# A change to a kernel

A Trainium2 kernel in raw Bass. Each change is traced through the code before it is run; then its result is given, and at the end why.

## The inputs

From the reference program:

~~~python
kernel_name = 'mk_conv_preact_d4_conv_nchw128_4a3cc7'
~~~

The reference program's inputs, by name, type and shape:

~~~text
x: float32 [8, 128, 64, 64]
L0_conv_conv_w: float32 [64, 64, 3, 3]
L0_conv_conv_b: float32 [64]
L0_conv_expand_w: float32 [64, 128]
L0_conv_concat_w: float32 [128, 64]
L0_conv_concat_b: float32 [64]
L0_conv_ln_g: float32 [64]
L0_conv_ln_b: float32 [64]
L0_conv_in_w: float32 [64, 256]
L0_conv_in_b: float32 [256]
L0_conv_conv1d_w: float32 [3, 128]
L0_conv_conv1d_b: float32 [128]
L0_conv_xproj_w: float32 [128, 36]
L0_conv_dt_w: float32 [4, 128]
L0_conv_dt_b: float32 [128]
L0_conv_A_log: float32 [128, 16]
L0_conv_D_ssm: float32 [128]
L0_conv_out_w: float32 [128, 64]
L0_conv_out_b: float32 [64]
L1_conv_w_down: float32 [128, 128, 9]
L1_conv_w_up: float32 [128, 128, 9]
L1_conv_w_right: float32 [128, 128, 9]
L1_conv_w_left: float32 [128, 128, 9]
L2_conv_w1: float32 [128, 128, 5, 1]
L2_conv_w3: float32 [128, 1, 3, 1]
L2_conv_w4: float32 [128, 3, 1, 8]
L3_conv_offset_w: float32 [27, 128, 3, 3]
L3_conv_offset_b: float32 [27]
L3_conv_dcn_w: float32 [128, 128, 3, 3]
L3_conv_dcn_b: float32 [128]
L3_conv_gamma: float32 [128]
L3_conv_beta: float32 [128]
~~~

## The kernel

This version passes the check below. Parts that the changes do not touch are left out, as marked.

~~~python
from contextlib import ExitStack
import concourse.bass as bass
import numpy as np
from concourse import mybir
F32 = mybir.dt.float32
F32R = mybir.dt.float32r
U32 = mybir.dt.uint32
ALU = mybir.AluOpType
ACT = mybir.ActivationFunctionType
AX_X = mybir.AxisListType.X
P = 128
B, H, W = 8, 64, 64
HW = H * W
CH = 512
NCH = HW // CH
ROWS = CH // W
HALF = 64
NS = 16
PADH, PADW = 3, 2
HP, WP = H + 2 * PADH, W + 2 * PADW
TAPS = 9
# ... lines 22 to 24 left out
def after(eng, sem, k, lag=0):
# ... lines 26 to 29 left out
    ident = np.eye(P, dtype=np.float32)
    group_mean = np.kron(np.eye(P // 4), np.full((4, 4), 0.25)).astype(np.float32)
    mean64 = np.zeros((P, P), np.float32)
    mean64[:HALF, :] = 1.0 / HALF
    centre = np.zeros((P, P), np.float32)
    for half in (0, HALF):
        centre[:HALF, half:half + HALF] = np.eye(HALF) - 1.0 / HALF
    pick = np.zeros((P, 32), np.float32)
    for k in range(64):
        pick[k, k % 32] = 1.0
    small = np.concatenate([ident, group_mean, mean64, centre, pick], axis=1)
    p = np.arange(P)
    base = np.zeros((P, 2, NCH, TAPS, 4), np.float32)
    for t in range(HW // P):
        for k in range(TAPS):
            base[:, 0, t // 4, k, t % 4] = 2 * t + p // W + k // 3
            base[:, 1, t // 4, k, t % 4] = p % W + k % 3
    return small, base.reshape(P, -1)
def group_norm_scales(nc, ctx_outer, G, summed=False):
    with ExitStack() as ctx:
        tag = G.tag
        mv = ctx.enter_context(nc.sbuf_tensor(f"gn_mv{tag}", [P, B, 2], F32))
        moments = ctx.enter_context(nc.sbuf_tensor(f"gn_moments{tag}", [P, 2, B], F32))
        mean = ctx.enter_context(nc.sbuf_tensor(f"gn_mean{tag}", [P, 2, B], F32))
        var = ctx.enter_context(nc.sbuf_tensor(f"gn_var{tag}", [P, B], F32))
        ps = ctx.enter_context(nc.psum_tensor(f"gn_ps{tag}", [P, 2, B], F32))
        (s_step, s_ps, s_std), done = G.gn_sems, G.gn_done
        S = done * (B + 8)
        G.gn_done += 1
        with nc.Block() as block:
            @block.vector
            def _(dve):
                if summed:
                    for half in (4, 2, 1):
                        if half < 4:
                            dve.wait_ge(s_step, S + 3 - half)
                        x = G.sums[:].rearrange("p b a c -> p (b a) c")
                        nc.vector.tensor_tensor(x[:, :, 0:half], x[:, :, 0:half], x[:, :, half:2 * half], ALU.add).then_inc(s_step, 1)
                    dve.wait_ge(s_step, S + 3)
                    nc.vector.tensor_scalar(moments[:].rearrange("p a b -> p b a"), G.sums[:, :, :, 0], 1.0 / HW, None,
                                            ALU.mult).then_inc(s_step, B)
                else:
                    for b in range(B):
                        nc.vector.bn_aggr(mv[:, b, :], G.stats[:, b, :, :].rearrange("p c s -> p (c s)")).then_inc(s_step, 1)
                    dve.wait_ge(s_step, S + B)
                    nc.vector.tensor_copy(moments[:, 0, :], mv[:, :, 0]).then_inc(s_step, 1)
                    nc.vector.tensor_tensor(var[:], mv[:, :, 0], mv[:, :, 0], ALU.mult).then_inc(s_step, 1)
                    dve.wait_ge(s_step, S + B + 2)
                    nc.vector.tensor_tensor(moments[:, 1, :], mv[:, :, 1], var[:], ALU.add).then_inc(s_step, 1)
                dve.wait_ge(s_ps, done + 1)
                nc.vector.tensor_copy(mean[:], ps[:]).then_inc(s_step, 1)
                dve.wait_ge(s_step, S + B + 4)
                nc.vector.tensor_tensor(var[:], mean[:, 0, :], mean[:, 0, :], ALU.mult).then_inc(s_step, 1)
                dve.wait_ge(s_step, S + B + 5)
                nc.vector.tensor_tensor(mean[:, 1, :], mean[:, 1, :], var[:], ALU.subtract).then_inc(s_step, 1)
                dve.wait_ge(s_std, done + 1)
                nc.vector.reciprocal(G.rstd[:], mv[:, :, 0]).then_inc(s_step, 1)
                dve.wait_ge(s_step, S + B + 7)
                nc.vector.scalar_tensor_tensor(G.shift[:], mean[:, 0, :], -1.0, G.rstd[:], ALU.mult, ALU.mult).then_inc(s_step, 1)
                dve.wait_ge(s_step, S + B + 8)
            @block.tensor
            def _(pe):
                pe.wait_ge(s_step, S + B + 3)
                nc.tensor.matmul(ps[:].rearrange("p a b -> p (a b)"), G.group_mean, moments[:].rearrange("p a b -> p (a b)"),
                                 start=True, stop=True).then_inc(s_ps, 1)
            @block.scalar
            def _(act):
                act.wait_ge(s_step, S + B + 6)
                nc.scalar.activation(mv[:, :, 0], mean[:, 1, :], ACT.Sqrt, bias=G.eps5[:, 0:1]).then_inc(s_std, 1)
def layer1(nc, G, outer, x1_dram):
    NG, NI, PAD, LINES = 2, G.NI, 1, H - 1
    HALFWAY = H // 2
    MID = TAPS // 2
    INSIDE = [(k, max(0, MID - k) // 2 * 2, W - max(0, k - MID) // 2 * 2) for k in (MID, *range(MID), *range(MID + 1, TAPS))]
    with ExitStack() as ctx:
        def sb(name, shape, dt=F32):
            return ctx.enter_context(nc.sbuf_tensor(name, shape, dt))
        def sem(name):
            return ctx.enter_context(nc.semaphore(name))
        weights2 = Layer2Weights(nc, G, outer, ctx)
        raw = sb("prop_raw", [P, TAPS * P])
        w_hi = sb("prop_w_hi", [P, 2, TAPS * P], F32R)
        w_lo = sb("prop_w_lo", [P, 2, TAPS * P], F32R)
        parts = [sb(f"prop_parts{s}", [P, 2, NI, W + 2 * PAD], F32R) for s in range(NG)]
        hi = [t[:, 0, :, :] for t in parts]
        lo = [t[:, 1, :, :] for t in parts]
        zero = sb("prop_zero", [P, NI, PAD])
        ps = [ctx.enter_context(nc.psum_tensor(f"prop_ps{s}", [P, 2, NI, W], F32)) for s in range(NG)]
        sums = [sb("prop_sum", [P, NI, W])] * NG
        s_zero, s_edge = sem("p_zero"), sem("p_edges_zero")
        s_late = sem("p_second_halves_landed")
        s_norm = [sem(f"p_S_normed{s}") for s in range(NG)]
        s_raw, s_whi, s_wlo = sem("p_raw_landed"), sem("p_w_hi"), sem("p_w_lo")
        s_conv = [sem(f"p_conv{s}") for s in range(NG)]
        s_sum = [sem(f"p_sum{s}") for s in range(NG)]
        s_new = [sem(f"p_new{s}") for s in range(NG)]
        s_hi = [sem(f"p_hi{s}") for s in range(NG)]
        s_lo = [sem(f"p_lo{s}") for s in range(NG)]
        s_added = sem("p_first_x1_added")
        XV = G.X[:].rearrange("p b (h w) -> p b h w", h=H)
        first_x1 = G.ring[:, 0:HW // (4 * P), :].rearrange("p r e -> p (r e)").rearrange("p (h w) -> p h w", h=H)
        names = ["w_down", "w_up", "w_right", "w_left"]
        def line(d, s, t):
            idx = t if d % 2 == 0 else t * -1 + (H - 1)
            if d < 2:
                return XV[:, NI * s:NI * s + NI, idx, :]
            return XV[:, NI * s:NI * s + NI, :, idx]
        with nc.Block() as block:
            @block.sync
            def _(sp):
                sp.dma_start(raw[:], G.d[names[0]]).then_inc(s_raw, 16)
                for b in range(NI, B):
                    sp.dma_start(G.X[:, b, 0:HALFWAY * W], x1_dram[:, b * HW:b * HW + HALFWAY * W]).then_inc(G.x_landed[b], 16)
                for b in range(G.KEEP, B):
                    sp.dma_start(G.X[:, b, HALFWAY * W:HW], x1_dram[:, b * HW + HALFWAY * W:(b + 1) * HW]).then_inc(s_late, 16)
                weights2.load(sp)
                sp.dma_start(first_x1[:].rearrange("p h w -> p (h w)"), x1_dram[:, 0:HW]).then_inc(G.first_x1_landed, 16)
                for d in range(1, 4):
                    sp.wait_ge(s_wlo, d)
                    sp.dma_start(raw[:], G.d[names[d]]).then_inc(s_raw, 16)
            @block.gpsimd
            def _(pool):
                pool.memset(zero[:].rearrange("p a b -> p (a b)"), 0.0).then_inc(s_zero, 1)
                for d in range(4):
                    pool.wait_ge(s_whi, d + 1)
                    pool.tensor_tensor(w_lo[:, d % 2, :], raw[:], w_hi[:, d % 2, :].bitcast(F32), ALU.subtract).then_inc(s_wlo, 1)
                clear = G.ring[0:W + 1, HW // (4 * P):, :]
                pool.memset(clear.rearrange("p r e -> p (r e)"), 0.0).then_inc(s_zero, 1)
                weights2.make(pool)
                pool.wait_ge(s_zero, 2)
                for x0 in range(0, W + 1, clear.shape[1]):
                    n = min(clear.shape[1], W + 1 - x0)
                    pool.dma_start(G.table[1, :, x0:x0 + n, :], clear[:, 0:n, :]).then_inc(G.table_cleared, 16)
            @block.scalar
            def _(act):
                act.wait_ge(s_zero, 1)
                for line_part in hi + lo:
                    for side in (0, PAD + W):
                        act.activation(line_part[:, :, side:side + PAD], zero[:], ACT.Copy).then_inc(s_edge, 1)
                def split(d):
                    if d >= 2:
                        for s in range(NG):
                            act.wait_ge(s_conv[s], LINES * (d - 1))
                    act.wait_ge(s_raw, 16 * (d + 1))
                    act.activation(w_hi[:, d % 2, :], raw[:], ACT.Copy).then_inc(s_whi, 1)
                def round_line(d, t, s):
                    act.activation(hi[s][:, :, PAD:PAD + W], line(d, s, t), ACT.Copy).then_inc(s_hi[s], 1)
                def normalise(s, first, n):
                    for b in range(NI * s, NI * s + NI):
                        x = XV[:, b, bass.ds(first, n), :].rearrange("p h w -> p (h w)")
                        act.activation(x, x, ACT.Identity, bias=G.shift[:, b:b + 1],
                                       scale=G.rstd[:, b:b + 1]).then_inc(s_norm[s], 1)
                def first_sweep():
                    for s in range(NG):
                        for b in range(NI * s, NI * s + NI):
                            act.wait_ge(G.x_landed[b], 32)
                        normalise(s, 0, 2)
                        act.wait_ge(s_norm[s], NI)
                        round_line(0, 0, s)
                        if s == 0:
                            split(0)
                    for first, last in ((1, HALFWAY - 1), (HALFWAY - 1, LINES)):
                        if first > 1:
                            act.wait_ge(s_late, 16 * (B - G.KEEP))
                            split(1)
                        with act.Fori(first, last) as t:
                            for s in range(NG):
                                normalise(s, t + 1, 1)
                                act.wait_ge(s_new[s], t)
                                round_line(0, t, s)
                    for s in range(NG):
                        act.wait_ge(s_new[s], LINES)
                        round_line(0, LINES, s)
                first_sweep()
                for d in range(1, 4):
                    for s in range(NG):
                        act.wait_ge(s_new[s], LINES * d)
                        act.wait_ge(s_lo[s], H * d)
                        round_line(d, 0, s)
                    if d + 1 < 4:
                        split(d + 1)
                    with act.Fori(1, H) as t:
                        for s in range(NG):
                            act.wait_ge(s_new[s], t + LINES * d)
                            round_line(d, t, s)
            @block.tensor
            def _(pe):
                pe.wait_ge(s_edge, 8)
                for d in range(4):
                    pe.wait_ge(s_wlo, d + 1)
                    with pe.Fori(1, H) as t:
                        for s in range(NG):
                            pe.wait_ge(s_hi[s], t + H * d)
                            for k, a, b in INSIDE:
                                pe.matmul(ps[s][:, 1, :, a:b], w_lo[:, d % 2, k * P:(k + 1) * P],
                                          hi[s][:, :, PAD + a + k - MID:PAD + b + k - MID],
                                          start=(k == MID), stop=False, skip_group_check=True)
                            pe.wait_ge(s_lo[s], t + H * d)
                            for k, a, b in INSIDE:
                                mm = pe.matmul(ps[s][:, :, :, a:b], w_hi[:, d % 2, k * P:(k + 1) * P],
                                               parts[s][:, :, :, PAD + a + k - MID:PAD + b + k - MID],
                                               start=False, stop=(k == TAPS - 1), skip_group_check=True)
                            mm.then_inc(s_conv[s], 1)
            @block.vector
            def _(dve):
                def rest_of_line(d, t, s):
                    dve.wait_ge(s_hi[s], t + (1 + H * d))
                    dve.tensor_tensor(lo[s][:, :, PAD:PAD + W], line(d, s, t), hi[s][:, :, PAD:PAD + W].bitcast(F32),
                                      ALU.subtract).then_inc(s_lo[s], 1)
                def add_first_x1(t):
                    dve.wait_ge(s_lo[0], t + (1 + H * 3))
                    x = line(3, 0, t)[:, 0, :]
                    dve.tensor_tensor(x, x, first_x1[:, :, t * -1 + (H - 1)], ALU.add).then_inc(s_added, 1)
                for d in range(4):
                    for s in range(NG):
                        rest_of_line(d, 0, s)
                    if d == 3:
                        dve.wait_ge(G.first_x1_landed, 16)
                    with dve.Fori(1, H) as t:
                        for s in range(NG):
                            dve.wait_ge(s_conv[s], t + LINES * d)
                            dve.tensor_copy(sums[s][:], ps[s][:, 1, :, :]).then_inc(s_sum[s], 1)
                            dve.wait_ge(s_sum[s], 2 * t + (2 * LINES * d - 1))
                            dve.tensor_tensor(sums[s][:], ps[s][:, 0, :, :], sums[s][:], ALU.add).then_inc(s_sum[s], 1)
                            dve.wait_ge(s_sum[s], 2 * t + 2 * LINES * d)
                            dve.scalar_tensor_tensor(line(d, s, t), sums[s][:], 0.0, line(d, s, t), ALU.max,
                                                     ALU.add).then_inc(s_new[s], 1)
                            rest_of_line(d, t, s)
                            if s == 0 and d == 3:
                                add_first_x1(t - 1)
                for s in range(NG):
                    dve.wait_ge(s_lo[s], 4 * H)
                add_first_x1(H - 1)
                dve.wait_ge(s_added, H)
class Layer2Weights:
    def __init__(self, nc, G, outer, ctx):
        def sb(where, name, shape):
            return where.enter_context(nc.sbuf_tensor(name, shape, F32))
        self.G = G
        G.w7, G.edge, G.w4 = sb(outer, "l2_w7", [P, K7, P]), sb(outer, "l2_edge", [P, 4, P]), sb(outer, "l2_w4", [P, GT, P])
        self.w1, self.w3 = sb(ctx, "l2_w1", [P, K1, P]), sb(ctx, "l2_w3", [P, K3, P])
        self.w4g, self.tmp = sb(ctx, "l2_w4g", [P, GT, 8]), sb(ctx, "l2_tmp", [P, P])
        self.landed = ctx.enter_context(nc.semaphore("c_weights_landed"))
        self.made = ctx.enter_context(nc.semaphore("c_weights_made"))
    def load(self, sp):
        d = self.G.d
        sp.dma_start(self.w1[:], d["l2_w1"]).then_inc(self.landed, 16)
        sp.dma_start(self.w3[:].rearrange("p a o -> p (a o)"), d["l2_w3"].to_broadcast([P, K3 * P])).then_inc(self.landed, 16)
        sp.dma_start(self.w4g[:], d["l2_w4"]).then_inc(self.landed, 16)
    def make(self, pool):
        w7, edge, w4, w1, w3, tmp = self.G.w7, self.G.edge, self.G.w4, self.w1, self.w3, self.tmp
        pool.wait_ge(self.landed, 48)
        n = 0
        def done(ins):
            nonlocal n
            n += 1
            ins.then_inc(self.made, 1)
            pool.wait_ge(self.made, n)
        for j in range(K7):
            first = True
            for a in range(K3):
                if 0 <= j - a < K1:
                    dst = w7[:, j, :] if first else tmp[:]
                    done(pool.tensor_tensor(dst, w1[:, j - a, :], w3[:, a, :], ALU.mult))
                    if not first:
                        done(pool.tensor_tensor(w7[:, j, :], w7[:, j, :], tmp[:], ALU.add))
                    first = False
        for e, (a, b1) in enumerate([(0, 3), (0, 4), (2, 0), (2, 1)]):
            done(pool.tensor_tensor(tmp[:], w1[:, b1, :], w3[:, a, :], ALU.mult))
            done(pool.tensor_scalar(edge[:, e, :], tmp[:], -1.0, None, ALU.mult))
        for k in range(GT):
            done(pool.tensor_copy(w4[:, k, :].rearrange("p (r g) -> p r g", g=8),
                                  self.w4g[:, k:k + 1, :].to_broadcast([P, P // 8, 8])))
def load_images_and_weights(nc, G, T, x_dram, clear):
    with ExitStack() as ctx:
        def sb(name, shape, dt=F32):
            return ctx.enter_context(nc.sbuf_tensor(name, shape, dt))
        expand = sb("w_expand", [P, HALF])
        concat = sb("w_concat", [P, HALF])
        folded = sb("w_folded", [P, P])
        in_raw = sb("w_in_raw", [P, 2 * P])
        cols = sb("w_cols", [P, 16])
        xproj = sb("w_xproj", [P, 36])
        inw = sb("w_inw", [P, P])
        c1row = sb("w_c1row", [P, 3 * P])
        xdt = sb("w_xdt", [4, P])
        dtw = sb("w_dtw", [4, P])
        ps = ctx.enter_context(nc.psum_tensor("w_ps", [P, 8, P], F32))
        s_zero, s_ld, s_mm, s_v, s_hw, s_st = [ctx.enter_context(nc.semaphore(f"w0_{n}"))
                                               for n in ("zero", "landed", "products", "made", "halves_landed", "stats")]
        s_exp = ctx.enter_context(nc.semaphore("w0_exponential"))
        concat_b, ln_g, ln_b, out_b, d_ssm = (cols[:, k:k + 1] for k in range(5))
        c1w = cols[:, 5:8]
        with nc.Block() as block:
            @block.gpsimd
            def _(pool):
                for t in (T.pairs, T.low, T.direct, folded, in_raw, cols, T.bc, T.out, T.fin_b, T.dt_b):
                    flat = t[:] if len(t.shape) == 2 else t[:].rearrange("p a b -> p (a b)")
                    pool.memset(flat, 0.0).then_inc(s_zero, 1)
                pool.memset(T.one[:], 1.0).then_inc(s_zero, 1)
                pool.memset(T.minus[:], -1.0).then_inc(s_zero, 1)
                pool.memset(T.zero[:], 0.0).then_inc(s_zero, 1)
                for flat in clear:
                    pool.memset(flat, 0.0).then_inc(s_zero, 1)
                pool.wait_ge(s_zero, 13 + len(clear))
            @block.sync
            def _(sp):
                sp.dma_start(G.small[:], G.d["small"]).then_inc(s_ld, 16)
                for b in range(4):
# ... lines 339 to 359 left out
            def _(pe):
                pe.wait_ge(s_ld, 1000)
                pe.matmul(ps[0:HALF, 0, 0:HALF], concat[:], expand[:], start=True, stop=True).then_inc(s_mm, 1)
                pe.matmul(ps[0:HALF, 4, 0:HALF], expand[:], concat[:], start=True, stop=True).then_inc(s_mm, 1)
                pe.wait_ge(s_v, 2)
                pe.matmul(ps[:, 0, :], folded[:], G.centre, start=True, stop=True).then_inc(s_mm, 1)
                pe.matmul(ps[:, 4, 0:1], G.centre, concat_b, start=True, stop=True).then_inc(s_mm, 1)
                pe.wait_ge(s_v, 4)
                pe.matmul(ps[:, 0, :], xdt[:], dtw[:], start=True, stop=True).then_inc(s_mm, 1)
                for h in range(2):
                    pe.matmul(ps[:, 4, h:h + 1], in_raw[:, h * P:(h + 1) * P], ln_b, start=True, stop=True).then_inc(s_mm, 1)
# ... lines 371 to 375 left out
            def _(dve):
# ... lines 377 to 385 left out
                dve.tensor_copy(folded[0:HALF, 0:HALF], ps[0:HALF, 0, 0:HALF]).then_inc(s_v, 1)
                dve.tensor_copy(T.direct[0:HALF, 0:HALF], ps[0:HALF, 4, 0:HALF]).then_inc(s_v, 1)
                dve.wait_ge(s_mm, 4)
                dve.tensor_copy(T.centred[:], ps[:, 0, :]).then_inc(s_v, 1)
                dve.tensor_copy(T.centred_b[:], ps[:, 4, 0:1]).then_inc(s_v, 1)
                dve.wait_ge(s_mm, 7)
                dve.tensor_copy(T.dt[:], ps[:, 0, :]).then_inc(s_v, 1)
                dve.tensor_tensor(T.in_b[:], T.in_b[:], ps[:, 4, 0:2], ALU.add).then_inc(s_v, 1)
# ... lines 394 to 422 left out
def layer0(nc, G, x_dram, x1_dram, c_dram):
# ... lines 424 to 428 left out
    with ExitStack() as ctx:
        def sb(name, shape, dt=F32):
            return ctx.enter_context(nc.sbuf_tensor(name, shape, dt))
# ... lines 432 to 469 left out
        pf = [ctx.enter_context(nc.psum_tensor(f"m_pf{i}", [P, CH], F32)) for i in range(2)]
        pB = ctx.enter_context(nc.psum_tensor("m_pB", [P, NB, CH], F32))
        pY = ctx.enter_context(nc.psum_tensor("m_pY", [P, CH], F32))
        pO = ctx.enter_context(nc.psum_tensor("m_pO", [P, CH], F32))
# ... lines 474 to 477 left out
        def sem(name):
            q = ctx.enter_context(nc.semaphore("m_" + name))
# ... lines 480 to 486 left out
        s.B, s.dA, s.U, s.S, s.HC, s.sum = (sem(n) for n in ("B", "dA", "U", "S", "HC", "sum"))
# ... lines 488 to 491 left out
        s.C = [ctx.enter_context(nc.semaphore(f"m_C_landed{q}")) for q in range(4)]
        s.xa = [ctx.enter_context(nc.semaphore(f"m_xa_landed{i}")) for i in range(2)]
        s.xbl = [ctx.enter_context(nc.semaphore(f"m_xb_landed{i}")) for i in range(2)]
        s.res = [ctx.enter_context(nc.semaphore(f"m_res_landed{i}")) for i in range(2)]
        s.stored = ctx.enter_context(nc.semaphore("m_stored"))
        s.passed = ctx.enter_context(nc.semaphore("m_waits_passed"))
# ... lines 498 to 507 left out
        def front_pe(g, b, c, what):
# ... lines 509 to 517 left out
            if what in ("tap 0", "tap 1", "tap 2"):
# ... lines 519 to 524 left out
                mm = pe.matmul(pf[0][:], T.scan_in[rows, j, :], un[rows, par, j:j + CH], start=(j == 0), stop=(j == 2))
                if j == 2:
                    mm.then_inc(s.cv, 1)
# ... lines 528 to 648 left out
        def program(eng, at, chunk, front, finish, before=lambda: None):
            def parts(n, one_ahead, two_ahead):
# ... lines 651 to 654 left out
            def image(b, last):
# ... lines 656 to 659 left out
                for c in range(NCH):
                    prev = place(c - 1) if c else (b * NCH - 1, b - 1, NCH - 1) if last else None
                    chunk(b * NCH + c, b, c, prev, lambda n: parts(n, place(c + 1), place(c + 2)))
            for n in range(NS):
                parts(n, None, (0, 0, 0))
            for n in range(NS):
                parts(n, (0, 0, 0), (1, 0, 1))
# ... lines 667 to 671 left out
        with nc.Block() as block:
            @block.sync
            def _(sp):
# ... lines 675 to 752 left out
                for b in range(KEEP, G.NI):
# ... lines 754 to 809 left out
            def _(act):
# ... lines 811 to 824 left out
                def statistics(g, b, c):
# ... lines 826 to 828 left out
                    act.activation(fin[:], x, ACT.Copy, accum_out=G.sums[:, bass.ds(b, 1), 0, c:c + 1].rearrange("p o c -> p (o c)")).then_inc(s.squares, 1)
                    after(act, s.squares, 2 * g)
                    apart(act, s.passed)
                    act.activation(fin[:], x, ACT.Square,
                                   accum_out=G.sums[:, bass.ds(b, 1), 1, c:c + 1].rearrange("p o c -> p (o c)")).then_inc(s.squares, 1)
# ... lines 834 to 900 left out
def layers2_and_3(nc, G, x1_dram, x3_dram, out):
    E = W + 1
    NT = CH // P
    NG = TAPS * NT
    DEEP = 3
    BEHIND = 2
    RING, ring = DEEP * NT, G.ring
# ... lines 908 to 911 left out
    QUAD, QUADS = 32, P // 32
# ... lines 913 to 949 left out
    with ExitStack() as ctx:
        def sb(name, shape, dt=F32):
            return ctx.enter_context(nc.sbuf_tensor(name, shape, dt))
        def sem(name):
            return ctx.enter_context(nc.semaphore(name))
        table = G.table
        base = sb("d_base", [P, 2, NCH, NG])
# ... lines 957 to 962 left out
        with ExitStack() as ctx2:
            def sb2(name, shape, dt=F32):
                return ctx2.enter_context(nc.sbuf_tensor(name, shape, dt))
            def bank(name, shape):
                return ctx2.enter_context(nc.psum_tensor(name, shape, F32))
# ... lines 968 to 979 left out
            mask = sb2("d_mask", [P, NG])
            V, F, T1 = (sb2(f"d_{n}", [P, 2, NG]) for n in ("V", "F", "T1"))
            I = sb2("d_I", [P, 2, NG], mybir.dt.int32)
            WT = sb2("d_WT", [P, 2, 2, NG])
            J = sb2("d_J", [P, NG])
            tb = sb2("d_table_base", [P, 1])
            IDX = sb2("d_idx", [P, NCH, NG], U32)
            W4 = sb2("d_w4", [P, NCH, NG * 4])
            idx_now = sb2("d_idx_now", [P, 2, NG], U32)
            w_now = sb2("d_w_now", [P, 2, NG * 4])
# ... lines 990 to 1018 left out
            def table_tile(s, m):
                if s.sampling or m % TILES < 2:
                    return tT[:, m % 2, :]
                return samp[:, m % 2, :]
            def table_bank(s, m):
                return ps_b if s.sampling or m % 2 == 0 else ps_s[0]
            s_wnow, s_inow, s_r0, s_st = sem("d_w_now"), sem("d_idx_now"), sem("d_corner0"), sem("d_stats")
            s_passed, s_passed_dve, s_passed_act = (sem(f"d_waits_passed{n}") for n in ("", "_dve", "_act"))
            s_land = [sem(f"d_tap_landed{i}") for i in range(DEEP)]
            s_tb = sem("d_table_base_set")
            XV = G.X[:].rearrange("p b (h w) -> p b h w", h=H)
            XF = G.X[:].rearrange("p b f -> p (b f)")
            SF = G.stats[:].rearrange("p b c s -> p (b c) s")
            SI = G.stats[:].rearrange("p b c s -> p b (c s)")
            class Pass:
                def __init__(self, p, sampling=True, preparing=True, first=False, adding=True):
                    self.p, self.sampling, self.preparing, self.first = p, sampling, preparing, first
                    self.adding = preparing and adding
                    self.q = p + 1
                def ahead(self, at, n):
                    if self.preparing and n in at:
                        return self.q, at[n]
                    if self.sampling and n + ALL in at:
                        return self.p, at[n + ALL]
                    return None
            def passes(eng, image, end=lambda: None):
                image(Pass(-1, sampling=False))
                image(Pass(0, first=True))
                with eng.Fori(1, B - 2) as p:
                    image(Pass(p))
                image(Pass(B - 2, adding=False))
                image(Pass(B - 1, preparing=False))
                end()
            with nc.Block() as block:
                @block.sync
                def _(sp):
                    def load_x1(q, i):
                        gA = NCH * q + i
                        after(sp, s_add, gA, 1)
                        apart(sp, s_passed)
                        sp.dma_start(x1[:], x1_dram[:, bass.ds(CH * gA, CH)]).then_inc(s_x1, 16)
                    for s in credited:
                        sp.sem_inc(s, CREDIT)
                    sp.sem_inc(s_add, NCH)
                    for dst, n in ((base[:].rearrange("p a c k -> p (a c k)"), "base"), (off_w[:], "off_w"),
                                   (off_b[:], "off_b"), (dcn_w[:], "dcn_w"), (vecs[:, 0:1], "dcn_b"),
                                   (vecs[:, 1:2], "gamma"), (vecs[:, 2:3], "beta")):
                        sp.dma_start(dst, G.d[n]).then_inc(s_const, 16)
                    sp.wait_ge(s_zero, 4)
                    sp.wait_ge(G.table_cleared, 16 * NCLEAR)
                    for a in range(2):
                        sp.dma_start(table[a, H, W:E, P:4 * P], xn[0:1, 0, 0:3 * P]).then_inc(s_border, 16)
                    sp.wait_ge(s_const, 16 * 7)
                    def image(s):
                        if not s.preparing:
                            return
                        q = s.q
                        after(sp, s_x, NCH * q + (NCH - 1))
                        apart(sp, s_passed)
                        sp.dma_start(x3_dram[q] if isinstance(q, int) else
                                     x3_dram[bass.ds(q, 1)].rearrange("o p f -> p (o f)"),
                                     G.X[:, q, :]).then_inc(s_x3, 16)
                        if s.adding:
                            load_x1(q + 1, 0)
                        flat = table[q % 2].rearrange("y x e -> (y x) e")
                        for m in range(ROUNDS):
                            if s.adding and m in X1_LOAD:
                                load_x1(q + 1, X1_LOAD[m])
                            after(sp, s_tT, ROUNDS * q + m)
                            apart(sp, s_passed)
                            sp.dma_start(flat[P * m:P * (m + 1), :], table_tile(s, m)).then_inc(s_tab[m % TILES], 16)
                        sp.dma_start(flat[E * E - 1:E * E, 0:P], table_tile(s, ROUNDS - 1)[P - 1:P, P:2 * P]).then_inc(s_tab[(ROUNDS - 1) % TILES], 16)
                    passes(sp, image)
                    for i in range(TILES):
                        sp.wait_ge(s_tab[i], 16 * IMAGE_STORES[i] * B)
                    sp.wait_ge(s_border, 32)
                    sp.wait_ge(s_x3, 16 * B)
                @block.gpsimd
                def _(pool):
                    pool.memset(xn2[:].rearrange("p a h w -> p (a h w)"), 0.0).then_inc(s_zero, 1)
                    pool.memset(zero[:], 0.0).then_inc(s_zero, 1)
                    pool.memset(xn[:].rearrange("p a f -> p (a f)"), 0.0).then_inc(s_zero, 1)
                    pool.memset(tb[:], 0.0).then_inc(s_zero, 1)
                    flat = table.rearrange("a y x e -> (a y x) e")
                    def image(s):
                        if not s.sampling:
                            return
                        if s.first:
                            pool.wait_ge(s_border, 32)
                            pool.wait_ge(G.table_cleared, 16 * NCLEAR)
                        for i in range(TILES):
                            pool.wait_ge(s_tab[i], 16 * IMAGE_STORES[i] * s.p + 16 * IMAGE_STORES[i])
                            apart(pool, s_passed)
                        for c in range(NCH):
                            gG = NCH * s.p + c
                            pool.wait_ge(s_inow, gG + 1)
                            apart(pool, s_passed)
                            for k in range(TAPS):
                                after(pool, s_mix, TAPS * gG + k, DEEP)
                                apart(pool, s_passed)
                                for m in range(NT * k, NT * k + NT):
                                    pool.indirect_dma_start(
                                        out=ring[:, m % RING, :], out_offset=None, in_=flat,
                                        in_offset=bass.IndirectOffsetOnAxis(ap=idx_now[:, c % 2, m:m + 1], axis=0),
                                    ).then_inc(s_land[k % DEEP], 16)
                    passes(pool, image)
                @block.scalar
                def _(act):
                    act.wait_ge(s_zero, 4)
                    def rows(dst, ready, p, c, above, below, side, scale, bias):
                        top, bottom = c == 0, c == NCH - 1
                        for r, k in ((0, above if top else 0), (above + ROWS, below if bottom else 0)):
                            if k:
                                act.activation(dst[:, r:r + k, :], zero[:, 0:k * dst.shape[2]].rearrange("p (h w) -> p h w", h=k),
                                               ACT.Copy)
                        lo = above if top else 0
                        n = above + ROWS + below - lo - (below if bottom else 0)
                        first = ROWS * c + lo - above
                        apart(act, s_passed_act)
                        act.activation(dst[:, lo:lo + n, side:side + W], XV[:, p, first:first + n, :],
                                       ACT.Identity, bias=bias, scale=scale).then_inc(ready, 1)
                    def keep_samples(gG, k):
                        after(act, s_turn, TAPS * gG + k)
                        after(act, s_dcn, TAPS * gG + k, 3)
                        act.activation(samp[:, k % 3, :], ps_s[k % 3][:].rearrange("p t c -> p (t c)"),
                                       ACT.Copy).then_inc(s_samp, 1)
                    def keep_output(gG):
                        act.wait_ge(s_dcn, TAPS * gG + (TAPS + CREDIT))
                        apart(act, s_passed_act)
                        act.activation(XF[:, bass.ds(CH * gG, CH)], ps_out[:], ACT.Identity,
                                       bias=vecs[:, 0:1]).then_inc(s_out, 1)
                    def sample(s, c, k):
                        gG = NCH * s.p + c
                        if k == 0:
                            act.wait_ge(s_wnow, gG + 1)
                            if c == 0:
                                act.wait_ge(s_x3, 16 * s.p + 16)
                        act.wait_ge(s_land[k % DEEP], 16 * NT * (TAPS // DEEP) * gG + 16 * NT * (k // DEEP + 1))
                        after(act, s_turn, TAPS * gG + k, 3)
                        for t in range(NT):
                            m = NT * k + t
                            r0 = act.activation(R[:, k % 3, t, :], ring[:, m % RING, 0:P], ACT.Copy,
                                                scale=w_now[:, c % 2, 4 * m:4 * m + 1])
                        r0.then_inc(s_r0, 1)
                        if k >= BEHIND:
                            keep_samples(gG, k - BEHIND)
                        elif not (s.first and c == 0):
                            keep_samples(gG - 1, k - BEHIND + TAPS)
                        if k == BEHIND and not (s.first and c == 0):
                            keep_output(gG - 1)
                    def deviation(q, which):
                        after(act, s_gn, GN * (2 * q + which) + 8)
                        act.activation(t3[:, 1:2], t3[:, 0:1], ACT.Sqrt, bias=G.eps5[:, 0:1]).then_inc(s_sd, 1)
                    def prepare(s, n):
                        if s.preparing:
                            q = s.q
                            if n in L_ROWS:
                                i = L_ROWS[n]
                                after(act, s_t3, NCH * q + i, 2)
                                if i == 0:
                                    after(act, s_gn, GN * 2 * q + (GN - 1))
                                rows(xn2[:, i % 2, :, :], s_xn2, q, i, PADH, PADH, PADW, norms[:, 0, 0:1], norms[:, 0, 1:2])
                            if n in L_GATE:
                                gL = NCH * q + L_GATE[n]
                                after(act, s_t4, gL)
                                after(act, s_x, gL, 1)
                                act.activation(gate[:], ps_b[:].rearrange("p t c -> p (t c)"), ACT.Copy).then_inc(s_gate, 1)
# ... lines 1186 to 1233 left out
                def _(pe):
# ... lines 1235 to 1240 left out
                    def gate_tap(q, i, k):
# ... lines 1242 to 1247 left out
                        mm = pe.matmul(ps_b[:].rearrange("p t (h w) -> p (t h) w", w=W), w4[:, k, :],
                                       xn2[:, i % 2, PADH:PADH + ROWS, 2 * k:2 * k + W], start=(k == 0), stop=(k == GT - 1))
                        if k == GT - 1:
                            mm.then_inc(s_t4, 1)
                    def column_tap(q, i, j):
# ... lines 1253 to 1265 left out
                        mm = pe.matmul(o3, w7[:, j, :], xn2[:, i % 2, j:j + ROWS, PADW:PADW + W],
                                       start=(j == 0), stop=(j == K7 - 1), skip_group_check=True)
                        if j == K7 - 1:
                            mm.then_inc(s_t3, 1)
# ... lines 1270 to 1281 left out
                    def offset_tap(q, i, tap):
# ... lines 1283 to 1291 left out
                        mm = pe.matmul(ps_a[QUAD * quad:QUAD * (quad + 1), :], off_w[:, tap, :],
                                       xn[:, i % 2, at:at + ROWS * E].rearrange("p (h w) -> p h w", w=E)[:, :, 0:W],
                                       start=(tap < QUADS), stop=(tap + QUADS >= TAPS))
                        if tap == TAPS - 1:
                            mm.then_inc(s_conv, 1)
# ... lines 1297 to 1351 left out
                def _(dve):
# ... lines 1353 to 1407 left out
                    def indices(q, i, first, last):
# ... lines 1409 to 1429 left out
                        do(11, lambda: dve.tensor_tensor(WT[:, 0, :, :], WT[:, 0, :, :],
                                                         mask[:].unsqueeze(1).to_broadcast([P, 2, NG]), ALU.mult))
                        do(12, lambda: dve.tensor_tensor(
                            W4[:, i, :].rearrange("p (n y x) -> p n y x", y=2, x=2),
                            WT[:, 0, :, :].rearrange("p y n -> p n y").unsqueeze(3).to_broadcast([P, NG, 2, 2]),
                            WT[:, 1, :, :].rearrange("p x n -> p n x").unsqueeze(2).to_broadcast([P, NG, 2, 2]),
# ... lines 1436 to 1491 left out
                    def image(s):
# ... lines 1493 to 1496 left out
                        if s.sampling:
                            dve.wait_ge(s_acc, NG * NCH)
                            dve.sem_inc(s_acc, -NG * NCH)
# ... lines 1500 to 1559 left out
def build_program(nc, d, out):
# ... lines 1561 to 1566 left out
    with ExitStack() as ctx:
        def sb(name, shape, dt=F32):
            return ctx.enter_context(nc.sbuf_tensor(name, shape, dt))
        G.X = sb("X", [P, B, HW])
        G.stats = sb("stats", [P, B, NCH, 6])
        G.sums = sb("sums", [P, B, 2, NCH])
# ... lines 1573 to 1581 left out
        G.gn_sems = [ctx.enter_context(nc.semaphore(n)) for n in ("gn_step", "gn_group_moments", "gn_std")]
        G.gn_done = 0
        G.KEEP, G.NI, G.RING = 2, 4, 12
        G.x_landed = [ctx.enter_context(nc.semaphore(f"x_landed{b}")) for b in range(B)]
        for n, stage in (("L0", lambda: layer0(nc, G, d["x"], x1, c_rows)), ("L1", lambda: layer1(nc, G, ctx, x1)),
                         ("L2", lambda: layers2_and_3(nc, G, x1, x3, out))):
            G.tag = n
            if n == "L1":
                G.ring = sb("d_ring", [P, G.RING, 4 * P])
                G.first_x1_landed = ctx.enter_context(nc.semaphore("first_x1_landed"))
                G.table_cleared = ctx.enter_context(nc.semaphore("second_table_cleared"))
                G.table = nc.dram_tensor("corner_table", (2, W + 1, W + 1, 4 * P), F32).ap()
# ... lines 1594 to 1646 left out
~~~

## The check

Each version is built for the chip and then run in the instruction-level simulator with its race detector on. The run must end, and the outputs must be finite and agree with the reference within bounds. A version can fail by a data race, a semaphore race, a deadlock, NaN or inf, wrong values, a read of memory that it has not written, or a refusal by the build. The simulator fills memory that was never written with NaN and refuses most reads of bytes that still belong to an earlier tile.

## Change 1, to the kernel above

~~~diff
--- before.py
+++ after.py
@@ -1099,7 +1099,7 @@
                     pool.memset(zero[:], 0.0).then_inc(s_zero, 1)
                     pool.memset(xn[:].rearrange("p a f -> p (a f)"), 0.0).then_inc(s_zero, 1)
                     pool.memset(tb[:], 0.0).then_inc(s_zero, 1)
-                    flat = table.rearrange("a y x e -> (a y x) e")
+                    flat = table.rearrange("a y x (u e) -> (a y x u) e", u=2)
                     def image(s):
                         if not s.sampling:
                             return
~~~

### Trace

1. The diff has one hunk. In the gpsimd block of `layers2_and_3`, `flat` changes from `"a y x e -> (a y x) e"` to `"a y x (u e) -> (a y x u) e"` with `u=2`. It touches the DRAM view used as `in_=flat` of the gather. No semaphore, slot, bank or buffer size is touched. The sync block's own `flat` is a different local name.

2. Shapes. `G.table` is `(2, W + 1, W + 1, 4 * P)` = (2, 65, 65, 512). The old view had 2·65·65 = 8450 rows of 512 floats. The new view has 16900 rows of 256 floats. `(u e)` splits 512 evenly and the memory is contiguous, so the rearrange itself is legal. Total elements are unchanged: 4,326,400.

3. How the index is used. The gather takes `IndirectOffsetOnAxis(ap=idx_now[:, c % 2, m:m + 1], axis=0)`, one index per partition, counted in rows of axis 0. The old byte address was idx·2048; the new one is idx·1024. The destination `ring[:, m % RING, :]` is still 512 floats, because `G.ring` is `[P, RING, 4 * P]`.

4. Are the indices doubled anywhere to match? The diff touches neither `indices` nor `tb` nor `idx_now`. The stores still place one pixel per 512-float row: `flat = table[q % 2].rearrange("y x e -> (y x) e")` and `flat[P * m:P * (m + 1), :]`. The index arithmetic is partly left out, but the earlier version passed with 512-float rows, so its indices name those rows.

5. Hand run. For idx 0 the address is 0 and the data is right. For idx 1 the gather should start at float 512; it starts at 256, the middle of row 0, so corner 0 receives corner 2 of pixel 0. For idx 2 it starts at float 512, which is row 1, not row 2. For idx 2112, in the middle, it starts at row 1056. For idx 4160 (y=64, x=0) it starts at row 2080, which is y=32, x=0. Only index 0 of the first table survives.

6. Could the transfer size be refused? The destination asks for 512 floats for one index while a source row is 256. The Trainium skill does not say how an indirect gather checks these sizes. If the length follows the destination, 512 contiguous floats are read from the halved address. If a check compares row lengths, the build stops. If only 256 floats landed, half of each ring slot would be old data. The printed lines do not decide this.

7. Bounds. The largest old index is 8449 at most; times 256 plus 512 is 2,163,456 floats, inside 4,326,400. No access leaves the table.

8. Never-written bytes? In the first sampling pass the addresses stay in the first half of table 0. Those rows are stored before `pool.wait_ge(s_tab[i], ...)` passes. Table 1 is zeroed across all 65 rows and columns by the `G.table[1, :, x0:x0 + n, :]` DMAs, and the pool waits on `G.table_cleared`. The data is finite, so no NaN is expected.

9. Ordering. Is a halved address possibly inside a table being rewritten? For p=1 the samples should lie in table 1. If the base is 4225 rows, the new start is 4225·256 floats, about row 2112 of table 0. In the same pass sync stores q=2 into `table[0]`, and the pool's waits cover only the stores of images up to p. So gather and store can overlap without an order. A detector that resolves run-time indices would report this.

10. Would the detector resolve them? The passing kernel gathers from the whole two-table view while sync writes the other table, so it cannot count the whole view as one racing read. It does clear all of table 1 before the first gather. Whether the run-time rows enter race tracking is not shown. The race thus remains possible, not certain.

11. Waits and counts. `s_land` still gets 16 per gather, NT gathers per tap. `act.wait_ge(s_land[k % DEEP], ...)` is met as before, so no hang follows.

12. Size of the error. `R` and the other corners are weighted sums of ring contents, then contracted with `dcn_w` into `keep_output`. Samples from y/2 rows away are unrelated activations for nearly all pixels, from image 0 on. This exceeds any tolerance.

13. Weighing. The wrong address is certain wherever the build accepts the view. A size refusal and a reported overlap from p=1 on are the rivals. The likeliest result is a completed run with finite but wrong samples.

Verdict before the run: it gives wrong values (chance of passing: 3 in 100).

### Result

The version failed with a data race.

~~~text
RaceCondition: Single-core race (core 0)
WRITE(corner_table) without proper synchronization with prior op READ(corner_table) that updates d_tap_landed2 to 2896, but this WRITE only waited on d_tap_landed2 >= 2880. Both are SDMA packets (numbered per (queue, engine) ring, over the whole run, in the order their producers registered them): prior is packet #565 on SWDGE queue 0 (qPoolDynamic) engine 1; current is packets on HWDGE queue of SP (qSPDynamicHW) engines 0,1,2,3,4,5,6,7,8,9,10,11,12,13,14,15 (#910 on engine 0): different DMA queues, and nothing but a waited semaphore orders packets across queues. Remedy: wait the earlier DMA's  [cut]
Prior Instruction I-13379 :  PL DMACopy out=[dt.float32@d_ring_set+4096:[[6144, 128], [1, 512]]] in=[dt.float32@corner_table_set:[[256, 16900], [1, 256]], dt.uint32@d_idx_now_set+44:[[72, 128], [1, 1]], R[Pool_last_index_13377]] queue=qPoolDynamic mode=Copy oob_is_err=True cce_op=AluOpType.bypass single_packet=False ant_dge_precooked=False  update:S[d_tap_landed2]+=16
Current Instruction I-11087 :  SP DMACopy out=[dt.float32@corner_table_set:R[SP_tmp_11085][[512, 128], [1, 512]], R64[SP_bcreg1_lo:SP_bcreg1_hi]] in=[dt.float32@d_tT_set:[[1024, 128], [1, 512]], R64[SP_bcreg1_lo:SP_bcreg1_hi]] queue=qSPDynamicHW mode=Copy oob_is_err=True cce_op=AluOpType.bypass single_packet=False ant_dge_precooked=True  update:S[d_table_stored2]+=16
~~~

## Why change 1 failed

Another version passed the same check. Against the failing version (the hunks that bear on the fault; 3 others are left out):

~~~diff
--- before.py
+++ after.py
@@ -1099,7 +1099,7 @@
                     pool.memset(zero[:], 0.0).then_inc(s_zero, 1)
                     pool.memset(xn[:].rearrange("p a f -> p (a f)"), 0.0).then_inc(s_zero, 1)
                     pool.memset(tb[:], 0.0).then_inc(s_zero, 1)
-                    flat = table.rearrange("a y x (u e) -> (a y x u) e", u=2)
+                    flat = table.rearrange("a y x e -> (a y x) e")
                     def image(s):
                         if not s.sampling:
                             return
~~~

The changed `flat` splits each 512-float table row into two index rows, while the indices and the sync stores still count whole rows. The message prints the source as `[[256, 16900], [1, 256]]` and the destination as 512 floats, so every gather starts at half its proper offset.

The prior DMA is identifiable. `d_tap_landed2` gains 3·4·16 = 192 per chunk and 1536 per image, and 2896 = 1536 + 7·192 + 16. That is p=1, c=7, k=2, first gather. `+44` = 36 + 8 and ring `+4096` = 8·512 both agree. The write had waited only on 2880, the end of chunk 6.

In pass 1 the indices should name table 1, from row 4225. Halved, they fall in the upper half of table 0, likely near row 3932 for chunk 7. Sync is then storing q=2 through `table[q % 2]`, which is table 0. Parity alone kept the two apart in the passing kernel.

The hunk shown restores the 512-float row and cures the fault. The 3 other hunks are not printed; the diff's heading says that they do not bear on the fault. A chip would be harmed (not run): the addresses are wrong, and the Trainium skill's DMA page says only a completion semaphore orders such DMAs.

The trace in hindsight. Step 9 found the reported pair: pass 1 gathers landing in table 0 while q=2 is stored there. Step 10 then left it "possible, not certain", saying that "Whether the run-time rows enter race tracking is not shown".

The second sentence of step 10 had nearly answered this. The passing kernel gathers through a view of both tables while sync writes one, so a checker that counted the whole view would have objected there. That leaves a checker that follows the actual rows or one that ignores the gather's reads; the message, which names the gather as the prior read, shows that its reads are tracked.

The pass arithmetic was not carried on. Chunk 7 reads begin about row 4225 + 56·65 = 7865, halved to about 3932, and stores of 128 rows per round reach that region late in the same pass. Nothing printed orders those stores after pass 1's final gathers.

Step 13 also ranked the output comparison first, although a race found during the run is met before any output is compared. The wrong values of steps 5 and 12 are a sound inference but no run shows them. The size refusal of step 6 did not occur.

To carry over. When a change rescales the row of an indirectly addressed DRAM view but not its indices, map each pass's addresses onto both halves of the double buffer. If parity was the only separation from concurrent stores, expect the race before the wrong values.
